# A change to a kernel

A Trainium2 kernel in Tile for eight cores. Each change is traced through the code before it is run; then its result is given, and at the end why.

## The inputs

From the reference program:

~~~python
kernel_name = 'mk_seq_postln_d1_jaxref_r8_e8b795'
~~~

The reference program's inputs, by name, type and shape, before any split over the cores:

~~~text
L0_attn_x: bfloat16 [4, 1024, 128]
L0_attn_Wqa: bfloat16 [128, 64]
L0_attn_Wqb: bfloat16 [64, 128]
L0_attn_Wkva: bfloat16 [128, 32]
L0_attn_Wkvb: bfloat16 [32, 64]
L0_attn_Wout: bfloat16 [128, 128]
L0_attn_bout: bfloat16 [128]
L0_ffn_Wqkv: bfloat16 [6, 128, 3072]
L0_ffn_q_scale: bfloat16 [6, 64]
L0_ffn_k_scale: bfloat16 [6, 64]
L0_ffn_Wo: bfloat16 [6, 1024, 128]
L0_ffn_ln_g: bfloat16 [6, 128]
L0_ffn_ln_b: bfloat16 [6, 128]
L0_ffn_W1: bfloat16 [6, 128, 682]
L0_ffn_b1: bfloat16 [6, 682]
L0_ffn_W2: bfloat16 [6, 341, 128]
L0_ffn_b2: bfloat16 [6, 128]
~~~

## The kernel

This version passes the check below. Parts that the changes do not touch are left out, as marked.

~~~python
import numpy as np
import ml_dtypes
import concourse.bass as bass
from concourse import mybir
bf = mybir.dt.bfloat16
f32 = mybir.dt.float32
AF = mybir.ActivationFunctionType
ALU = mybir.AluOpType
AX = mybir.AxisListType
PSUM = bass.MemoryType.PSUM
NEG = -30000.0
DEPTH = 6
def input_shard_spec():
    return {
        "L0_attn_x": (("core_a", "core_b"), None, None),
        "L0_attn_Wqb": (None, "hbm"),
        "L0_attn_Wkvb": (None, "hbm"),
        "L0_attn_Wout": ("hbm", None),
    }
def _bf(a):
    return np.ascontiguousarray(np.asarray(a, np.float32).astype(ml_dtypes.bfloat16))
def _tables():
# ... lines 23 to 31 left out
    base = (2 * j + 0.4 * 64) / (1.4 * 64)
    def rot(theta, sc=1.0):
        m = np.zeros((128, 128))
        for hp in range(2):
            a = 64 * hp + j
            b = a + 32
            m[a, a] = np.cos(theta) * sc
            m[b, a] = -np.sin(theta) * sc
            m[b, b] = np.cos(theta) * sc
            m[a, b] = np.sin(theta) * sc
        return m
    R = np.zeros((128, 64, 128))
# ... lines 44 to 48 left out
    b4 = np.tile(base, 4)[:, None]
# ... lines 50 to 81 left out
def kernel(tc, ins, outs):
    nc = tc.nc
    T = {k: nc.inline_tensor(v, name="tab_" + k) for k, v in _tables().items()}
    pid = nc.partition_id()
    half = pid % 2
    pair = (pid // 2) * 2
    X = ins["L0_attn_x"]
    out = outs[0]
    from contextlib import ExitStack
    with ExitStack() as st:
        cp = st.enter_context(tc.tile_pool(name="const", bufs=1))
        wp = st.enter_context(tc.tile_pool(name="work", bufs=2))
        sp = st.enter_context(tc.tile_pool(name="state", bufs=1))
        lp_ = st.enter_context(tc.tile_pool(name="layer", bufs=2))
        pbig = st.enter_context(tc.tile_pool(name="pbig", bufs=3, space=PSUM))
        psml = st.enter_context(tc.tile_pool(name="psml", bufs=2, space=PSUM))
        def big(shape=(128, 1024), dt=f32):
            return pbig.tile(list(shape), dt, tag="big", name="big")
        def small(shape, dt=f32):
            return psml.tile(list(shape), dt, tag="small", name="small")
        def ctile(name, shape, dt=bf, src=None, eng=None):
            t = cp.tile(list(shape), dt, name=name)
            if src is not None:
                (eng or nc.sync).dma_start(out=t[:], in_=src)
            return t
        xB = cp.tile([128, 8, 128], bf, name="xB")
        nc.sync.dma_start(out=xB[:], in_=X[0].rearrange("(c p) d -> p c d", p=128))
        ident = ctile("ident", (128, 128), src=T["ident"][:, :], eng=nc.scalar)
        WA = cp.tile([128, 96], bf, name="WA")
        nc.scalar.dma_start(out=WA[:, 0:64], in_=ins["L0_attn_Wqa"][:, :])
        nc.scalar.dma_start(out=WA[:, 64:96], in_=ins["L0_attn_Wkva"][:, :])
        WB = cp.tile([96, 64], bf, name="WB")
# ... lines 114 to 119 left out
        prow = cp.tile([31, 128], bf, name="prow")
# ... lines 121 to 123 left out
        for i, nm in ((18, "L0_ffn_q_scale"), (24, "L0_ffn_k_scale")):
# ... lines 125 to 127 left out
        qsb = cp.tile([128, 12, 64], bf, name="qsb")
# ... lines 129 to 137 left out
        mask0 = cp.tile([128, 64], bf, name="mask0")
        nc.sync.dma_start(out=mask0[:], in_=T["mask2"][bass.ds(half, 1)].rearrange("o p f -> (o p) f"))
        flag = cp.tile([128, 1], f32, name="flag")
        nc.sync.dma_start(out=flag[:], in_=T["flag"][bass.ds(half, 1)].rearrange("o p f -> (o p) f"))
        Wl, Wol, W1l, W1g, W2l = {}, {}, {}, {}, {}
        b1r = cp.tile([6, DEPTH, 128], bf, name="b1r")
        nc.gpsimd.memset(b1r[:], 0.0)
        R = ctile("R", (128, 64, 128))
        M = ctile("M", (128, 128))
        sqk = ctile("sqk", (128, 2, 64), f32)
        def load_layer(l):
            w = lp_.tile([128, 3072], bf, tag="Wqkv", name="Wqkv")
            wo = lp_.tile([128, 8, 128], bf, tag="Wo", name="Wo")
            w1 = lp_.tile([128, 6, 128], bf, tag="W1", name="W1")
            w2 = lp_.tile([128, 3, 128], bf, tag="W2", name="W2")
            Wl[l], Wol[l], W1l[l], W2l[l] = w, wo, w1, w2
            W1g[l] = lp_.tile([128, 6, 128], bf, tag="W1g", name="W1g")
            nc.gpsimd.memset(w1[:, 2, 64:128], 0.0)
            nc.gpsimd.memset(w1[:, 5, 64:128], 0.0)
            nc.gpsimd.memset(w2[64:128, 2, :], 0.0)
            nc.sync.dma_start(out=Wl[l][:], in_=ins["L0_ffn_Wqkv"][l])
            nc.sync.dma_start(out=Wol[l][:], in_=ins["L0_ffn_Wo"][l].rearrange("(t p) d -> p t d", p=128))
            W1 = ins["L0_ffn_W1"][l]
            for hf in range(2):
                o = 341 * hf
                nc.sync.dma_start(out=W1l[l][:, 3 * hf : 3 * hf + 2, :], in_=W1[:, o : o + 256].rearrange("p (i c) -> p i c", i=2))
                nc.sync.dma_start(out=W1l[l][:, 3 * hf + 2, 0:85], in_=W1[:, o + 256 : o + 341])
                b1 = ins["L0_ffn_b1"][l]
                nc.sync.dma_start(out=b1r[3 * hf : 3 * hf + 2, l, :], in_=b1[o : o + 256].rearrange("(i c) -> i c", i=2))
                nc.sync.dma_start(out=b1r[3 * hf + 2 : 3 * hf + 3, l, 0:85], in_=b1[o + 256 : o + 341].unsqueeze(0))
            W2 = ins["L0_ffn_W2"][l]
            nc.sync.dma_start(out=W2l[l][:, 0:2, :], in_=W2[0:256].rearrange("(i p) d -> p i d", p=128))
            nc.sync.dma_start(out=W2l[l][0:85, 2, :], in_=W2[256:341])
# ... lines 171 to 175 left out
        recy = [sp.tile([128, 8, 2, 128], bf, name=f"recy{s}") for s in range(4)]
        rech = [sp.tile([128, 8, 48], bf, name=f"rech{l}") for l in range(DEPTH)]
        recp = [sp.tile([128, 8, 16], bf, name=f"recp{l}") for l in range(DEPTH)]
        recf = [sp.tile([128, 8, 128], bf, name=f"recf{s}") for s in range(4)]
# ... lines 180 to 183 left out
        semof = {id(r): cc.sems[i] for i, r in enumerate(allrec)}
        def bcast(rec, src):
            if len(rec.shape) == 4:
                cc.remote_dma_broadcast_einops(rec[:], src, remote_sem=semof[id(rec)], repeat="R p a f -> S p R a f")
            else:
                cc.remote_dma_broadcast_einops(rec[:], src, remote_sem=semof[id(rec)], repeat="R p f -> S p R f")
            cc.wait_inc(semof[id(rec)], 16, acquire=[rec[:]])
        ppsum = small((128, 31), bf)
        nc.tensor.transpose(ppsum[:], prow[:], ident[0:31, 0:31])
        pc = cp.tile([128, 31], f32, name="pc")
        nc.vector.tensor_copy(pc[:], ppsum[:])
        pcb = cp.tile([128, 31], bf, name="pcb")
        nc.vector.tensor_copy(pcb[:], ppsum[:])
        def clampsmall(t, n):
            m = wp.tile([128, 768], f32, tag="clm", name="clm", bufs=1)
            nc.vector.tensor_tensor(m[:, :n], t, t, ALU.mult)
            nc.vector.tensor_scalar(m[:, :n], m[:, :n], 1e-30, 1e-15, ALU.is_lt, ALU.mult)
            nc.vector.tensor_tensor(t, t, m[:, :n], ALU.add)
        clampsmall(pc[:, 18:30], 12)
        clampsmall(qsb[:].rearrange("p a b -> p (a b)"), 768)
        nw = cp.tile([128, 12], f32, name="nw")
        nc.vector.tensor_tensor(nw[:], pc[:, 18:30], pc[:, 18:30], ALU.mult)
        nc.vector.reciprocal(nw[:], nw[:])
        nsel = cp.tile([128, 12, 2], bf, name="nsel")
        for hp in range(2):
            nc.vector.tensor_scalar(nsel[:, :, hp], nw[:], hsel[:, hp : hp + 1], None, ALU.mult)
        mhalf = cp.tile([128, 128], f32, name="mhalf")
        nc.gpsimd.memset(mhalf[:], -0.5)
        ones = cp.tile([128, 1], bf, name="ones")
        nc.gpsimd.memset(ones[:], 1.0)
        biasT = cp.tile([6, DEPTH, 128], bf, name="biasT")
        def prep_layer(l):
            W = Wl[l]
            for i, o in ((l, 0), (6 + l, 1024)):
                v = W[:, o : o + 1024].rearrange("p (h d) -> p h d", d=64)
                nc.gpsimd.tensor_tensor(v, v, qsb[:, i, :].unsqueeze(1).to_broadcast([128, 16, 64]), ALU.mult)
            bp = small((128, 6))
            for i in range(6):
                nc.tensor.matmul(bp[:, i : i + 1], W1l[l][:, i, :], pcb[:, 6 + l : 7 + l], start=True, stop=True)
            bs = wp.tile([128, 6], bf, tag="bs", name="bs")
            nc.vector.tensor_copy(bs[:], bp[:])
            bt = small((6, 128), bf)
            nc.tensor.transpose(bt[:], bs[:], ident[:])
            nc.vector.tensor_tensor(biasT[:, l, :], bt[:], b1r[:, l, :], ALU.add)
            nc.gpsimd.tensor_scalar(
                W1g[l][:].rearrange("p a b -> p (a b)"), W1l[l][:].rearrange("p a b -> p (a b)"), pc[:, l : l + 1], None, ALU.mult
            )
        WQ = cp.tile([96, 80], bf, name="WQ")
        WR = cp.tile([96, 80], bf, name="WR")
# ... lines 233 to 237 left out
        WV = cp.tile([96, 16], bf, name="WV")
# ... lines 239 to 243 left out
        xT = cp.tile([128, 8, 128], bf, name="xT")
# ... lines 245 to 252 left out
        AT = cp.tile([96, 1024], bf, name="AT")
        nc.scalar.activation(AT[:], ap_[:], AF.Copy)
        qkp = big((80, 1024))
        qkr = big((80, 1024))
        for i in range(2):
            nc.tensor.matmul(qkp[:, 512 * i : 512 * i + 512], WQ[:], AT[:, 512 * i : 512 * i + 512], start=True, stop=True)
            nc.tensor.matmul(qkr[:, 512 * i : 512 * i + 512], WR[:], AT[:, 512 * i : 512 * i + 512], start=True, stop=True)
        t1 = cp.tile([80, 1024], bf, name="t1")
        t2 = cp.tile([80, 1024], bf, name="t2")
        qk = cp.tile([80, 1024], bf, name="qk")
        nc.vector.tensor_tensor(t1[:], qkp[:], ropec[:], ALU.mult)
        nc.vector.tensor_tensor(t2[:], qkr[:], ropes[:], ALU.mult)
        nc.vector.tensor_tensor(qk[:], t1[:], t2[:], ALU.add)
        KZ = cp.tile([64, 4, 1024], bf, name="KZ")
        nc.gpsimd.memset(KZ[:], 0.0)
        for g in range(2):
            for a in range(4):
                r = 32 * g + 8 * a
                (nc.sync if a % 2 else nc.scalar).dma_start(out=KZ[r : r + 8, a, :], in_=qk[64 + 8 * g : 72 + 8 * g, :])
        Vx = cp.tile([128, 8, 2, 9], bf, name="Vx")
        nc.vector.memset(Vx[:], 1.0)
        vps = small((128, 8, 16))
        for c in range(8):
            nc.tensor.matmul(vps[:, c, :], AT[64:96, 128 * c : 128 * c + 128], WV[64:96, :], start=True, stop=True)
        nc.vector.tensor_copy(Vx[:, :, :, 0:8], vps[:].rearrange("p c (g d) -> p c g d", g=2))
        linv1 = sp.tile([128, 8, 8], f32, name="linv1")
        ymsg = [sp.tile([128, 2, 128], bf, name=f"ymsg{s}") for s in range(4)]
        for s in (3, 0, 1, 2):
            for hf in range(2):
                c = s + 4 * hf
                O = small((128, 8, 9))
                for kc in range(c + 1):
                    S = big((128, 2, 4, 128))
                    diag = kc == c
                    if diag:
                        for g in range(2):
                            nc.tensor.matmul(
                                S[:, g], ident[:], causal[:].unsqueeze(1).to_broadcast([128, 4, 128]),
                                start=True, stop=False, skip_group_check=True,
                            )
                    for a in range(4):
                        for g in range(2):
                            nc.tensor.matmul(
                                S[:, g, a, :], KZ[32 * g : 32 * g + 32, a, 128 * kc : 128 * kc + 128],
                                qk[32 * g : 32 * g + 32, 128 * c : 128 * c + 128],
                                start=not diag, stop=True, skip_group_check=True,
                            )
                    PT = wp.tile([128, 8, 128], bf, tag="PT2", name="PT1", bufs=3)
# ... lines 301 to 309 left out
                at = wp.tile([128, 64], bf, tag="at1", name="at1")
# ... lines 311 to 316 left out
                ats = wp.tile([64, 128], bf, tag="ats1", name="ats1")
# ... lines 318 to 324 left out
        def layernorm(out_ap, xc):
            xcs = wp.tile([128, 128], f32, tag="xcs", name="xcs")
            nc.scalar.activation(xcs[:], xc[:], AF.Copy)
            sq = wp.tile([128, 128], bf, tag="fsq", name="fsq")
            nc.scalar.activation(sq[:], xc[:], AF.Square)
            vp = small((128, 1))
            nc.tensor.matmul(vp[:], sq[:], meanm[:, 0:1], start=True, stop=True)
            v = wp.tile([128, 1], f32, tag="rv", name="rv")
            nc.vector.tensor_scalar(v[:], vp[:], 1e-5, None, ALU.add)
            r = wp.tile([128, 1], f32, tag="rr", name="rr")
            nc.gpsimd.tensor_tensor(r[:], v[:], mhalf[:, 0:1], ALU.pow)
            rB = small((128, 128))
            nc.tensor.transpose(rB[:], r[:].to_broadcast([128, 128]), identf[:])
            nc.vector.tensor_tensor(out_ap, xcs[:], rB[:], ALU.mult)
        x1 = [sp.tile([128, 128], f32, name=f"x1_{s}") for s in range(4)]
        def first_ln(s):
            y = wp.tile([128, 128], f32, tag="y1", name="y1")
            a = recy[s][:, bass.ds(pair, 1), bass.ds(half, 1), :].rearrange("p a b f -> p (a b f)")
            b = recy[s][:, bass.ds(pair + 1, 1), bass.ds(half, 1), :].rearrange("p a b f -> p (a b f)")
            nc.vector.tensor_tensor(y[:], a, b, ALU.add)
            z = wp.tile([128, 128], f32, tag="z1", name="z1")
            xo = xT[:, bass.ds(half * 4 + s, 1), :].rearrange("p a f -> p (a f)")
            nc.vector.scalar_tensor_tensor(z[:], y[:], pc[:, 30:31], xo, ALU.add, ALU.add)
            zc = small((128, 128))
            nc.tensor.matmul(zc[:], cenf[:], z[:], start=True, stop=True)
            layernorm(x1[s][:], zc)
        def make_xs(x, xs):
            nc.gpsimd.tensor_copy(xs[0:64, 0:128], x[0:64, :])
            nc.gpsimd.tensor_copy(xs[64:128, 1:129], x[64:128, :])
        xs_cur = [None] * 4
        def new_xs(s, tag):
            t = wp.tile([128, 129], bf, tag=f"{tag}{s}", name=f"{tag}{s}", bufs=2)
            return t
        first_done = {}
        def layer_input(l, s, x):
            xs = new_xs(s, "xsa")
            make_xs(x, xs)
            xs_cur[s] = xs
            if s == 3:
                nc.gpsimd.memset(xs[0:64, 128:129], 0.0)
                m = wp.tile([128, 48], bf, tag="hmsg", name="hmsg", bufs=2)
                nc.gpsimd.memset(m[:], 0.0)
                nc.gpsimd.tensor_copy(m[:, 0:33], xs[:, 96:129])
                bcast(rech[l], m[:])
        xcur = list(x1)
        for s in (3, 0, 1, 2):
            first_ln(s)
            layer_input(0, s, x1[s])
        linv2 = sp.tile([128, DEPTH * 4, 16], bf, name="linv2")
        def qk_norm_rot(l, xs_ap, n, rows, halo):
            W = Wl[l]
            qn = wp.tile([128, 1 if halo else 2, 8, n], bf, tag=f"qn_{n}", name="qn", bufs=1 if halo else 2)
            sqs = {}
            q1s = {}
            for nm, o in (("k", 1024),) if halo else (("q", 0), ("k", 1024)):
                ps = big((128, 8, n)) if n == 128 else small((128, 8, n))
                for t in range(8):
                    nc.tensor.matmul(ps[:, t, :], W[:, o + 128 * t : o + 128 * t + 128], xs_ap, start=True, stop=True)
                q1 = wp.tile([128, 8, n], bf, tag=f"{nm}1_{n}", name=f"{nm}1")
                nc.scalar.activation(q1[:], ps[:], AF.Copy)
                sq = wp.tile([128, 8, n], bf, tag=f"{nm}sq_{n}", name=f"{nm}sq")
                eng = nc.vector if nm == "q" else nc.gpsimd
                eng.tensor_tensor(sq[:], q1[:], q1[:], ALU.mult)
                q1s[nm], sqs[nm] = q1, sq
            n2 = small((n, 32))
            c0 = 16 if halo else 0
            for nm in sqs:
                i0 = 0 if nm == "q" else 16
                pi = l if nm == "q" else 6 + l
                for t in range(8):
                    nc.tensor.matmul(n2[:, i0 + 2 * t : i0 + 2 * t + 2], sqs[nm][:, t, :], nsel[:, pi, :], start=True, stop=True)
            nv = wp.tile([n, 32], f32, tag=f"nv{n}", name="nv")
            nc.vector.tensor_scalar(nv[:, c0:32], n2[:, c0:32], 1e-24, None, ALU.max)
            ln = wp.tile([n, 32], f32, tag=f"ln{n}", name="ln")
            nc.scalar.activation(ln[:, c0:32], nv[:, c0:32], AF.Ln)
            rb = wp.tile([n, 32], bf, tag=f"rb{n}", name="rb")
            nc.scalar.activation(rb[:, c0:32], ln[:, c0:32], AF.Exp, scale=-0.5)
            for nm in sqs:
                i0 = 0 if nm == "q" else 16
                rp = small((128, 8, n), bf)
                for t in range(8):
                    for hp in range(2):
                        i1 = i0 + 2 * t + hp
                        nc.tensor.transpose(
                            rp[64 * hp : 64 * hp + 64, t, :], rb[:, i1 : i1 + 1].to_broadcast([n, 64]), ident[0:n, 0:n],
                            tile_position=(0, 64 * hp),
                        )
                nc.vector.tensor_tensor(qn[:, 1 if nm == "k" and not halo else 0], q1s[nm][:], rp[:], ALU.mult)
            return qn
        def rotate(qn):
            src = qn[:].rearrange("p a t (b i) -> p (a t b) i", i=64)
            o = wp.tile([128, 2, 8, 128], bf, tag="qkr", name="qkr")
            dst = o[:].rearrange("p a t (b hh i) -> p a (t b) hh i", b=2, hh=2)
            for hh in range(2):
                ps = big((128, 32, 32))
                for i in range(32):
                    nc.tensor.matmul(
                        ps[:, i, :], R[:, 32 * hh + i, :], src[:, :, 32 * hh + i], start=True, stop=True, skip_group_check=True
                    )
                nc.vector.tensor_tensor(
                    dst[:, :, :, hh, :], ps[:].rearrange("p i (a tb) -> p a tb i", a=2),
                    sqk[:, :, 32 * hh : 32 * hh + 32].unsqueeze(2).to_broadcast([128, 2, 16, 32]), ALU.mult,
                )
            return o
        def rotate_halo(kn):
            ps = small((128, 32, 8))
            for i in range(32):
                nc.tensor.matmul(ps[:, i, :], R[:, 32 + i, :], kn[:, :, i], start=True, stop=True, skip_group_check=True)
            o = wp.tile([128, 8, 32], bf, tag="kh", name="kh", bufs=1)
            nc.vector.tensor_tensor(
                o[:], ps[:].rearrange("p i t -> p t i"), sqk[:, 1, 32:64].unsqueeze(1).to_broadcast([128, 8, 32]), ALU.mult
            )
            return o
        prev = {}
        def attention(l, s, x):
            W = Wl[l]
            VY = wp.tile([128, 1024], bf, tag="VY", name="VY")
            xs = xs_cur[s]
            if s == 0:
                hx = wp.tile([128, 48], bf, tag="hx", name="hx")
                hsrc = rech[l][:, bass.ds(pair, 1), :].rearrange("p a f -> p (a f)")
                nc.vector.tensor_scalar(hx[:], hsrc, flag[:, 0:1], None, ALU.mult)
                nc.gpsimd.tensor_copy(xs[64:128, 0:1], hx[64:128, 32:33])
                h = qk_norm_rot(l, hx[:, 0:32], 32, 32, True)
                kh = rotate_halo(h[:, 0])
                kp = small((128, 8, 32))
                nc.tensor.matmul(kp[:], M[:], kh[:], start=True, stop=True)
                kpv = wp.tile([128, 8, 32], bf, tag="kpvh", name="kpvh")
                nc.scalar.activation(kpv[:], kp[:], AF.Copy)
                prev["kp"] = kpv[:]
                vh = big((32, 1024))
                for i in range(2):
                    nc.tensor.matmul(vh[:, 512 * i : 512 * i + 512], hx[:, 0:32], W[:, 2048 + 512 * i : 2560 + 512 * i], start=True, stop=True)
                nc.scalar.activation(VY[0:32, :], vh[:], AF.Copy)
            else:
                nc.gpsimd.tensor_copy(xs[64:128, 0:1], xs_cur[s - 1][64:128, 128:129])
                nc.sync.dma_start(out=VY[0:32, :], in_=prev["V"][96:128, :])
            xa = xs[:, 0:128]
            vps_ = big()
            for i in range(2):
                nc.tensor.matmul(vps_[:, 512 * i : 512 * i + 512], xa, W[:, 2048 + 512 * i : 2560 + 512 * i], start=True, stop=True)
            V = wp.tile([128, 1024], bf, tag="V", name="V", bufs=3)
            nc.scalar.activation(V[:], vps_[:], AF.Copy)
            nc.sync.dma_start(out=VY[32:128, :], in_=V[0:96, :])
            qkn = qk_norm_rot(l, xa, 128, 128, False)
            qkr = rotate(qkn)
            q, k = qkr[:, 0], qkr[:, 1]
            kpp = small((128, 8, 2, 32))
            nc.tensor.matmul(
                kpp[:], M[:], k.rearrange("p t (b two i) -> p t b two i", two=2, i=32)[:, :, :, 1, :], start=True, stop=True
            )
            kp = wp.tile([128, 8, 2, 32], bf, tag="kp", name="kp", bufs=3)
            nc.scalar.activation(kp[:], kpp[:], AF.Copy)
            S = big((128, 2, 8, 2, 32))
            mk = mask0 if s == 0 else mask
            for hp in range(2):
                nc.tensor.matmul(
                    S[:, hp].rearrange("p t r i -> p t (r i)"), ident[:], mk[:].unsqueeze(1).to_broadcast([128, 8, 64]),
                    start=True, stop=False, skip_group_check=True,
                )
            kpold = prev["kp"]
            for t in range(8):
                for hp in range(2):
                    pr = slice(64 * hp, 64 * hp + 64)
                    def kb(b):
                        return k[pr, t, 32 * b : 32 * b + 32]
                    lx = [kb(0), kb(1), kb(2), kb(3)]
                    qx = [1, 1, 3, 3]
                    ly = [kpold[pr, t, :], kb(0), kp[pr, t, 0, :], kb(2)]
                    qy = [0, 0, 2, 2]
                    for r, (ls, qs) in enumerate(((lx, qx), (ly, qy))):
                        for b in range(4):
                            nc.tensor.matmul(
                                S[32 * b : 32 * b + 32, hp, t, r, :], ls[b], q[pr, t, 32 * qs[b] : 32 * qs[b] + 32],
                                start=False, stop=True, skip_group_check=True, tile_position=(64 * hp, 32 * b),
                            )
            prev["kp"] = kp[:, :, 1, :]
            prev["V"] = V
            PT = wp.tile([128, 2, 8, 2, 32], bf, tag="PT2", name="PT2", bufs=3)
            nc.scalar.activation(PT[:].rearrange("p a b c d -> p (a b c d)"), S[:].rearrange("p a b c d -> p (a b c d)"), AF.Exp, scale=8.0)
            O = big((128, 2, 8, 2, 32))
            lpA = small((128, 16))
            lpB = small((128, 16))
            for t in range(8):
                for hp in range(2):
                    for qb in range(4):
                        rt = qb // 2
                        rows = slice(64 * rt, 64 * rt + 64)
                        reg = 0 if qb % 2 else 1
                        vt = V if qb % 2 else VY
                        h = 2 * t + hp
                        nc.tensor.matmul(
                            O[64 * hp : 64 * hp + 64, rt, t, qb % 2, :], vt[rows, 64 * h : 64 * h + 64], PT[rows, hp, t, reg, :],
                            start=True, stop=True, skip_group_check=True, tile_position=(64 * rt, 64 * hp),
                        )
            for t in range(8):
                for hp in range(2):
                    for qb in range(4):
                        rt = qb // 2
                        rows = slice(64 * rt, 64 * rt + 64)
                        reg = 0 if qb % 2 else 1
                        h = 2 * t + hp
                        lp = lpB if rt else lpA
                        nc.tensor.matmul(
                            lp[32 * qb : 32 * qb + 32, h : h + 1], PT[rows, hp, t, reg, :], ones[rows, :],
                            start=True, stop=True, skip_group_check=True, tile_position=(64 * rt, 32 * qb),
                        )
            li = linv2[:, 4 * l + s, :]
# ... lines 533 to 535 left out
            osb = wp.tile([128, 8, 2, 64], bf, tag="osb", name="osb")
            nc.scalar.activation(
                osb[:].rearrange("p t r i -> p r t i"), O[:].rearrange("p r t b i -> p r t (b i)"), AF.Copy
            )
            lb = small((128, 8, 128), bf)
            for t in range(8):
                for hp in range(2):
                    nc.tensor.transpose(
                        lb[64 * hp : 64 * hp + 64, t, :], li[:, 2 * t + hp : 2 * t + hp + 1].to_broadcast([128, 64]), ident[:],
                        tile_position=(0, 64 * hp),
                    )
            aT = wp.tile([128, 8, 128], bf, tag="aT", name="aT")
            nc.vector.tensor_tensor(aT[:], osb[:].rearrange("p t r i -> p t (r i)"), lb[:], ALU.mult)
            yp = small((128, 128))
            for t in range(8):
                nc.tensor.matmul(yp[:], Wol[l][:, t, :], aT[:, t, :], start=(t == 0), stop=(t == 7))
            xm = wp.tile([128, 128], f32, tag=f"xm{s}", name="xm")
            nc.vector.tensor_tensor(xm[:], yp[:], x[:], ALU.add)
            return xm
        xs2 = [None] * 4
        def ffn_input(l, s, xm):
            xs = new_xs(s, "xsf")
            xs2[s] = xs
            make_xs(xm, xs)
            if s == 3:
                m = wp.tile([128, 16], bf, tag="pmsg", name="pmsg")
                nc.gpsimd.memset(m[:], 0.0)
                nc.gpsimd.tensor_copy(m[64:128, 0:1], xs[64:128, 128:129])
                bcast(recp[l], m[:])
        def ffn(l, s, xm):
            xs = xs2[s]
            if s == 0:
                hsrc = recp[l][64:128, bass.ds(pair, 1), 0:1].rearrange("p a f -> p (a f)")
                nc.vector.tensor_scalar(xs[64:128, 0:1], hsrc, flag[64:128, 0:1], None, ALU.mult)
            else:
                nc.gpsimd.tensor_copy(xs[64:128, 0:1], xs2[s - 1][64:128, 128:129])
            xc = small((128, 128))
            nc.tensor.matmul(xc[:], cen[:], xs[:, 0:128], start=True, stop=True)
            xn = wp.tile([128, 128], bf, tag="xn", name="xn")
            layernorm(xn[:], xc)
            hg = big((128, 8, 128))
            nc.tensor.matmul(hg[:, 0:4, :], biasT[:, l, :], onehot[:, 0:512], start=True, stop=False, skip_group_check=True)
            nc.tensor.matmul(hg[:, 4:6, :], biasT[:, l, :], onehot[:, 512:768], start=True, stop=False, skip_group_check=True)
            for i in range(6):
                nc.tensor.matmul(hg[:, i, :], W1g[l][:, i, :], xn[:], start=False, stop=True, skip_group_check=True)
            gl = wp.tile([128, 3, 128], bf, tag="gl", name="gl")
            nc.scalar.activation(gl[:], hg[:, 3:6, :], AF.Gelu)
            hT = wp.tile([128, 3, 128], bf, tag="hT", name="hT")
            nc.vector.tensor_tensor(hT[:], hg[:, 0:3, :], gl[:], ALU.mult)
            fp = small((128, 128))
            for i in range(3):
                nc.tensor.matmul(fp[:], W2l[l][:, i, :], hT[:, i, :], start=(i == 0), stop=(i == 2))
            xo = wp.tile([128, 128], f32, tag=f"xo{s}", name="xo")
            nc.vector.scalar_tensor_tensor(xo[:], fp[:], pc[:, 12 + l : 13 + l], xm[:], ALU.add, ALU.add)
            return xo
        def final(s, x):
            z = wp.tile([128, 128], f32, tag="z1", name="z1")
            nc.vector.tensor_tensor(z[:], x[:], x1[s][:], ALU.add)
            zc = small((128, 128))
            nc.tensor.matmul(zc[:], z[:], cenf[:], start=True, stop=True)
            v = wp.tile([128, 1], f32, tag="fv", name="fv")
            sq = wp.tile([128, 128], bf, tag="fsq", name="fsq")
            nc.scalar.activation(sq[:], zc[:], AF.Square, accum_out=v[:])
            v2 = wp.tile([128, 1], f32, tag="fv2", name="fv2")
            nc.vector.tensor_scalar(v2[:], v[:], 1.0 / 128, 1e-5, ALU.mult, ALU.add)
            r = wp.tile([128, 1], f32, tag="fr", name="fr")
            nc.gpsimd.tensor_tensor(r[:], v2[:], mhalf[:, 0:1], ALU.pow)
            ob = wp.tile([128, 128], bf, tag="ob", name="ob")
            nc.vector.tensor_scalar(ob[:], zc[:], r[:, 0:1], None, ALU.mult)
            bcast(recf[s], ob[:])
            o4 = out.rearrange("b (hf c p) d -> c p (b hf) d", hf=2, p=128)
            nc.sync.dma_start(out=o4[s], in_=recf[s][:])
        for l in range(DEPTH):
            if 0 < l < DEPTH - 1:
                load_layer(l + 1)
            xms = [None] * 4
            for s in range(4):
                xms[s] = attention(l, s, xcur[s])
                ffn_input(l, s, xms[s])
            if l + 1 < DEPTH:
                prep_layer(l + 1)
            for s in range(4):
                xcur[s] = ffn(l, s, xms[s])
                if l + 1 < DEPTH:
                    layer_input(l + 1, s, xcur[s])
                else:
                    final(s, xcur[s])
~~~

## The check

Each version is built for the chip and then run in the instruction-level simulator with its race detector on. The run must end, and the outputs must be finite and agree with the reference within bounds. A version can fail by a data race, a semaphore race, a deadlock, NaN or inf, wrong values, a read of memory that it has not written, or a refusal by the build. The simulator fills memory that was never written with NaN and refuses most reads of bytes that still belong to an earlier tile. Tile gives a tile its slot at its first write; tiles of one tag take their slots in the order in which the code first writes them, while other ready work may be reordered; a deadlock over slots is found when the kernel is built.

## Change 1, to the kernel above

~~~diff
--- before.py
+++ after.py
@@ -277,7 +277,7 @@
         nc.vector.tensor_copy(Vx[:, :, :, 0:8], vps[:].rearrange("p c (g d) -> p c g d", g=2))
         linv1 = sp.tile([128, 8, 8], f32, name="linv1")
         ymsg = [sp.tile([128, 2, 128], bf, name=f"ymsg{s}") for s in range(4)]
-        for s in (3, 0, 1, 2):
+        for s in (3, 2, 1, 0):
             for hf in range(2):
                 c = s + 4 * hf
                 O = small((128, 8, 9))
@@ -351,14 +351,19 @@
         def make_xs(x, xs):
             nc.gpsimd.tensor_copy(xs[0:64, 0:128], x[0:64, :])
             nc.gpsimd.tensor_copy(xs[64:128, 1:129], x[64:128, :])
-        xs_cur = [None] * 4
-        def new_xs(s, tag):
-            t = wp.tile([128, 129], bf, tag=f"{tag}{s}", name=f"{tag}{s}", bufs=2)
-            return t
-        first_done = {}
-        def layer_input(l, s, x):
-            xs = new_xs(s, "xsa")
-            make_xs(x, xs)
+        xs_cur = {}
+        xs2 = {}
+        xcur = list(x1)
+        xms = {}
+        I32 = mybir.dt.int32
+        def nosync(ins, prev):
+            tc.add_manual_dep(
+                ins.ins, prev.ins.name,
+                mybir.DependencyInfo(mybir.DependencyClass.NoSync, mybir.DependencyReason.DATA), reason="table order",
+            )
+        def layer_input(l, s):
+            xs = wp.tile([128, 129], bf, tag=f"xsa{s}", name=f"xsa{s}", bufs=2)
+            make_xs(xcur[s], xs)
             xs_cur[s] = xs
             if s == 3:
                 nc.gpsimd.memset(xs[0:64, 128:129], 0.0)
@@ -366,56 +371,119 @@
                 nc.gpsimd.memset(m[:], 0.0)
                 nc.gpsimd.tensor_copy(m[:, 0:33], xs[:, 96:129])
                 bcast(rech[l], m[:])
-        xcur = list(x1)
-        for s in (3, 0, 1, 2):
-            first_ln(s)
-            layer_input(0, s, x1[s])
         linv2 = sp.tile([128, DEPTH * 4, 16], bf, name="linv2")
-        def qk_norm_rot(l, xs_ap, n, rows, halo):
+        def rsqrt_norm(n2, n, c0):
+            nv = wp.tile([n, 32], f32, tag=f"nv{n}", name="nv")
+            x = nv[:, c0:32]
+            nc.vector.tensor_scalar(x, n2[:, c0:32], 1e-24, None, ALU.max)
+            it = wp.tile([n, 32], I32, tag=f"it{n}", name="it")
+            nc.vector.tensor_scalar(it[:, c0:32], x.bitcast(I32), 1, -1, ALU.logical_shift_right, ALU.bitwise_xor)
+            iy = wp.tile([n, 32], I32, tag=f"iy{n}", name="iy")
+            nc.vector.tensor_scalar(iy[:, c0:32], it[:, c0:32], 1.0, float(0x5F3759E0), ALU.mult, ALU.add)
+            y = iy[:, c0:32].bitcast(f32)
+            h = wp.tile([n, 32], f32, tag=f"nh{n}", name="nh")
+            t = wp.tile([n, 32], f32, tag=f"nt{n}", name="nt")
+            hh, tt = h[:, c0:32], t[:, c0:32]
+            nc.gpsimd.tensor_tensor(hh, y, y, ALU.mult)
+            nc.gpsimd.tensor_tensor(hh, hh, x, ALU.mult)
+            nc.gpsimd.tensor_scalar(tt, hh, 0.375, -1.25, ALU.mult, ALU.add)
+            nc.gpsimd.tensor_tensor(tt, tt, hh, ALU.mult)
+            rb = wp.tile([n, 32], bf, tag=f"rb{n}", name="rb")
+            nc.vector.scalar_tensor_tensor(rb[:, c0:32], tt, 1.875, y, ALU.add, ALU.mult)
+            return rb
+        def norm_weights(n2, sq, i0, pi):
+            for t in range(8):
+                nc.tensor.matmul(n2[:, i0 + 2 * t : i0 + 2 * t + 2], sq[:, t, :], nsel[:, pi, :], start=True, stop=True)
+        def bcast_norm(rb, i0, n):
+            rp = small((128, 8, n), bf)
+            for t in range(8):
+                for hp in range(2):
+                    i1 = i0 + 2 * t + hp
+                    nc.tensor.transpose(
+                        rp[64 * hp : 64 * hp + 64, t, :], rb[:, i1 : i1 + 1].to_broadcast([n, 64]), ident[0:n, 0:n],
+                        tile_position=(0, 64 * hp),
+                    )
+            return rp
+        P = {}
+        def g_halo(l):
             W = Wl[l]
-            qn = wp.tile([128, 1 if halo else 2, 8, n], bf, tag=f"qn_{n}", name="qn", bufs=1 if halo else 2)
-            sqs = {}
-            q1s = {}
-            for nm, o in (("k", 1024),) if halo else (("q", 0), ("k", 1024)):
-                ps = big((128, 8, n)) if n == 128 else small((128, 8, n))
+            hx = wp.tile([128, 48], bf, tag="hx", name="hx", bufs=1)
+            hsrc = rech[l][:, bass.ds(pair, 1), :].rearrange("p a f -> p (a f)")
+            nc.vector.tensor_scalar(hx[:], hsrc, flag[:, 0:1], None, ALU.mult)
+            nc.gpsimd.tensor_copy(xs_cur[0][64:128, 0:1], hx[64:128, 32:33])
+            ps = small((128, 8, 32))
+            for t in range(8):
+                nc.tensor.matmul(ps[:, t, :], W[:, 1024 + 128 * t : 1152 + 128 * t], hx[:, 0:32], start=True, stop=True)
+            k1 = wp.tile([128, 8, 32], bf, tag="hk1", name="hk1", bufs=1)
+            nc.scalar.activation(k1[:], ps[:], AF.Copy)
+            sq = wp.tile([128, 8, 32], bf, tag="hsq", name="hsq", bufs=1)
+            nc.gpsimd.tensor_tensor(sq[:], k1[:], k1[:], ALU.mult)
+            yield
+            n2 = small((32, 32))
+            norm_weights(n2, sq, 16, 6 + l)
+            rb = rsqrt_norm(n2, 32, 16)
+            vh = big((32, 1024))
+            for i in range(2):
+                nc.tensor.matmul(
+                    vh[:, 512 * i : 512 * i + 512], hx[:, 0:32], W[:, 2048 + 512 * i : 2560 + 512 * i], start=True, stop=True
+                )
+            nc.scalar.activation(P["VY", 0][0:32, :], vh[:], AF.Copy)
+            yield
+            rp = bcast_norm(rb, 16, 32)
+            kn = wp.tile([128, 8, 32], bf, tag="hkn", name="hkn", bufs=1)
+            nc.vector.tensor_tensor(kn[:], k1[:], rp[:], ALU.mult)
+            ps = small((128, 32, 8))
+            for i in range(32):
+                nc.tensor.matmul(ps[:, i, :], R[:, 32 + i, :], kn[:, :, i], start=True, stop=True, skip_group_check=True)
+            kh = wp.tile([128, 8, 32], bf, tag="kh", name="kh", bufs=1)
+            nc.vector.tensor_tensor(
+                kh[:], ps[:].rearrange("p i t -> p t i"), sqk[:, 1, 32:64].unsqueeze(1).to_broadcast([128, 8, 32]), ALU.mult
+            )
+            yield
+            kp = small((128, 8, 32))
+            nc.tensor.matmul(kp[:], M[:], kh[:], start=True, stop=True)
+            kpv = wp.tile([128, 8, 32], bf, tag="kpvh", name="kpvh", bufs=1)
+            nc.scalar.activation(kpv[:], kp[:], AF.Copy)
+            P["kold", 0] = kpv[:]
+        def g_proj(l, s):
+            W = Wl[l]
+            xs = xs_cur[s]
+            if s > 0:
+                nc.gpsimd.tensor_copy(xs[64:128, 0:1], xs_cur[s - 1][64:128, 128:129])
+            xa = xs[:, 0:128]
+            q1s, sqs = [], []
+            for nm, o in (("q", 0), ("k", 1024)):
+                ps = big((128, 8, 128))
                 for t in range(8):
-                    nc.tensor.matmul(ps[:, t, :], W[:, o + 128 * t : o + 128 * t + 128], xs_ap, start=True, stop=True)
-                q1 = wp.tile([128, 8, n], bf, tag=f"{nm}1_{n}", name=f"{nm}1")
+                    nc.tensor.matmul(ps[:, t, :], W[:, o + 128 * t : o + 128 * t + 128], xa, start=True, stop=True)
+                q1 = wp.tile([128, 8, 128], bf, tag=f"{nm}1", name=f"{nm}1")
                 nc.scalar.activation(q1[:], ps[:], AF.Copy)
-                sq = wp.tile([128, 8, n], bf, tag=f"{nm}sq_{n}", name=f"{nm}sq")
-                eng = nc.vector if nm == "q" else nc.gpsimd
-                eng.tensor_tensor(sq[:], q1[:], q1[:], ALU.mult)
-                q1s[nm], sqs[nm] = q1, sq
-            n2 = small((n, 32))
-            c0 = 16 if halo else 0
-            for nm in sqs:
-                i0 = 0 if nm == "q" else 16
-                pi = l if nm == "q" else 6 + l
-                for t in range(8):
-                    nc.tensor.matmul(n2[:, i0 + 2 * t : i0 + 2 * t + 2], sqs[nm][:, t, :], nsel[:, pi, :], start=True, stop=True)
-            nv = wp.tile([n, 32], f32, tag=f"nv{n}", name="nv")
-            nc.vector.tensor_scalar(nv[:, c0:32], n2[:, c0:32], 1e-24, None, ALU.max)
-            ln = wp.tile([n, 32], f32, tag=f"ln{n}", name="ln")
-            nc.scalar.activation(ln[:, c0:32], nv[:, c0:32], AF.Ln)
-            rb = wp.tile([n, 32], bf, tag=f"rb{n}", name="rb")
-            nc.scalar.activation(rb[:, c0:32], ln[:, c0:32], AF.Exp, scale=-0.5)
-            for nm in sqs:
-                i0 = 0 if nm == "q" else 16
-                rp = small((128, 8, n), bf)
-                for t in range(8):
-                    for hp in range(2):
-                        i1 = i0 + 2 * t + hp
-                        nc.tensor.transpose(
-                            rp[64 * hp : 64 * hp + 64, t, :], rb[:, i1 : i1 + 1].to_broadcast([n, 64]), ident[0:n, 0:n],
-                            tile_position=(0, 64 * hp),
-                        )
-                nc.vector.tensor_tensor(qn[:, 1 if nm == "k" and not halo else 0], q1s[nm][:], rp[:], ALU.mult)
-            return qn
-        def rotate(qn):
+                sq = wp.tile([128, 8, 128], bf, tag=f"{nm}sq", name=f"{nm}sq")
+                (nc.vector if nm == "q" else nc.gpsimd).tensor_tensor(sq[:], q1[:], q1[:], ALU.mult)
+                q1s.append(q1), sqs.append(sq)
+            yield
+            vp = big()
+            for i in range(2):
+                nc.tensor.matmul(vp[:, 512 * i : 512 * i + 512], xa, W[:, 2048 + 512 * i : 2560 + 512 * i], start=True, stop=True)
+            V = wp.tile([128, 1024], bf, tag="V", name="V", bufs=3)
+            nc.scalar.activation(V[:], vp[:], AF.Copy)
+            VY = wp.tile([128, 1024], bf, tag="VY", name="VY", bufs=2)
+            nc.sync.dma_start(out=VY[32:128, :], in_=V[0:96, :])
+            P["V", s], P["VY", s] = V, VY
+            n2 = small((128, 32))
+            norm_weights(n2, sqs[0], 0, l)
+            norm_weights(n2, sqs[1], 16, 6 + l)
+            rb = rsqrt_norm(n2, 128, 0)
+            yield
+            qn = wp.tile([128, 2, 8, 128], bf, tag="qn", name="qn")
+            for i in range(2):
+                rp = bcast_norm(rb, 16 * i, 128)
+                nc.vector.tensor_tensor(qn[:, i], q1s[i][:], rp[:], ALU.mult)
+            yield
             src = qn[:].rearrange("p a t (b i) -> p (a t b) i", i=64)
             o = wp.tile([128, 2, 8, 128], bf, tag="qkr", name="qkr")
             dst = o[:].rearrange("p a t (b hh i) -> p a (t b) hh i", b=2, hh=2)
-            for hh in range(2):
+            for hh in (1, 0):
                 ps = big((128, 32, 32))
                 for i in range(32):
                     nc.tensor.matmul(
@@ -425,56 +493,23 @@
                     dst[:, :, :, hh, :], ps[:].rearrange("p i (a tb) -> p a tb i", a=2),
                     sqk[:, :, 32 * hh : 32 * hh + 32].unsqueeze(2).to_broadcast([128, 2, 16, 32]), ALU.mult,
                 )
-            return o
-        def rotate_halo(kn):
-            ps = small((128, 32, 8))
-            for i in range(32):
-                nc.tensor.matmul(ps[:, i, :], R[:, 32 + i, :], kn[:, :, i], start=True, stop=True, skip_group_check=True)
-            o = wp.tile([128, 8, 32], bf, tag="kh", name="kh", bufs=1)
-            nc.vector.tensor_tensor(
-                o[:], ps[:].rearrange("p i t -> p t i"), sqk[:, 1, 32:64].unsqueeze(1).to_broadcast([128, 8, 32]), ALU.mult
-            )
-            return o
-        prev = {}
-        def attention(l, s, x):
-            W = Wl[l]
-            VY = wp.tile([128, 1024], bf, tag="VY", name="VY")
-            xs = xs_cur[s]
-            if s == 0:
-                hx = wp.tile([128, 48], bf, tag="hx", name="hx")
-                hsrc = rech[l][:, bass.ds(pair, 1), :].rearrange("p a f -> p (a f)")
-                nc.vector.tensor_scalar(hx[:], hsrc, flag[:, 0:1], None, ALU.mult)
-                nc.gpsimd.tensor_copy(xs[64:128, 0:1], hx[64:128, 32:33])
-                h = qk_norm_rot(l, hx[:, 0:32], 32, 32, True)
-                kh = rotate_halo(h[:, 0])
-                kp = small((128, 8, 32))
-                nc.tensor.matmul(kp[:], M[:], kh[:], start=True, stop=True)
-                kpv = wp.tile([128, 8, 32], bf, tag="kpvh", name="kpvh")
-                nc.scalar.activation(kpv[:], kp[:], AF.Copy)
-                prev["kp"] = kpv[:]
-                vh = big((32, 1024))
-                for i in range(2):
-                    nc.tensor.matmul(vh[:, 512 * i : 512 * i + 512], hx[:, 0:32], W[:, 2048 + 512 * i : 2560 + 512 * i], start=True, stop=True)
-                nc.scalar.activation(VY[0:32, :], vh[:], AF.Copy)
-            else:
-                nc.gpsimd.tensor_copy(xs[64:128, 0:1], xs_cur[s - 1][64:128, 128:129])
-                nc.sync.dma_start(out=VY[0:32, :], in_=prev["V"][96:128, :])
-            xa = xs[:, 0:128]
-            vps_ = big()
-            for i in range(2):
-                nc.tensor.matmul(vps_[:, 512 * i : 512 * i + 512], xa, W[:, 2048 + 512 * i : 2560 + 512 * i], start=True, stop=True)
-            V = wp.tile([128, 1024], bf, tag="V", name="V", bufs=3)
-            nc.scalar.activation(V[:], vps_[:], AF.Copy)
-            nc.sync.dma_start(out=VY[32:128, :], in_=V[0:96, :])
-            qkn = qk_norm_rot(l, xa, 128, 128, False)
-            qkr = rotate(qkn)
-            q, k = qkr[:, 0], qkr[:, 1]
+            P["qk", s] = o
+            yield
             kpp = small((128, 8, 2, 32))
             nc.tensor.matmul(
-                kpp[:], M[:], k.rearrange("p t (b two i) -> p t b two i", two=2, i=32)[:, :, :, 1, :], start=True, stop=True
+                kpp[:], M[:], o[:, 1].rearrange("p t (b two i) -> p t b two i", two=2, i=32)[:, :, :, 1, :], start=True, stop=True
             )
             kp = wp.tile([128, 8, 2, 32], bf, tag="kp", name="kp", bufs=3)
             nc.scalar.activation(kp[:], kpp[:], AF.Copy)
+            P["kp", s] = kp
+            if s < 3:
+                P["kold", s + 1] = kp[:, :, 1, :]
+                nc.sync.dma_start(out=P["VY", s + 1][0:32, :], in_=V[96:128, :])
+        order = {"gelu": None, "exp": None}
+        def g_attn(l, s):
+            x = xcur[s]
+            V, VY, qkr, kp, kpold = P["V", s], P["VY", s], P["qk", s], P["kp", s], P["kold", s]
+            q, k = qkr[:, 0], qkr[:, 1]
             S = big((128, 2, 8, 2, 32))
             mk = mask0 if s == 0 else mask
             for hp in range(2):
@@ -482,7 +517,6 @@
                     S[:, hp].rearrange("p t r i -> p t (r i)"), ident[:], mk[:].unsqueeze(1).to_broadcast([128, 8, 64]),
                     start=True, stop=False, skip_group_check=True,
                 )
-            kpold = prev["kp"]
             for t in range(8):
                 for hp in range(2):
                     pr = slice(64 * hp, 64 * hp + 64)
@@ -498,10 +532,14 @@
                                 S[32 * b : 32 * b + 32, hp, t, r, :], ls[b], q[pr, t, 32 * qs[b] : 32 * qs[b] + 32],
                                 start=False, stop=True, skip_group_check=True, tile_position=(64 * hp, 32 * b),
                             )
-            prev["kp"] = kp[:, :, 1, :]
-            prev["V"] = V
             PT = wp.tile([128, 2, 8, 2, 32], bf, tag="PT2", name="PT2", bufs=3)
-            nc.scalar.activation(PT[:].rearrange("p a b c d -> p (a b c d)"), S[:].rearrange("p a b c d -> p (a b c d)"), AF.Exp, scale=8.0)
+            e = nc.scalar.activation(
+                PT[:].rearrange("p a b c d -> p (a b c d)"), S[:].rearrange("p a b c d -> p (a b c d)"), AF.Exp, scale=8.0
+            )
+            if s == 3 and order["gelu"] is not None:
+                nosync(e, order["gelu"])
+            order["exp"] = e
+            yield
             O = big((128, 2, 8, 2, 32))
             lpA = small((128, 16))
             lpB = small((128, 16))
@@ -537,6 +575,7 @@
             nc.scalar.activation(
                 osb[:].rearrange("p t r i -> p r t i"), O[:].rearrange("p r t b i -> p r t (b i)"), AF.Copy
             )
+            yield
             lb = small((128, 8, 128), bf)
             for t in range(8):
                 for hp in range(2):
@@ -551,10 +590,8 @@
                 nc.tensor.matmul(yp[:], Wol[l][:, t, :], aT[:, t, :], start=(t == 0), stop=(t == 7))
             xm = wp.tile([128, 128], f32, tag=f"xm{s}", name="xm")
             nc.vector.tensor_tensor(xm[:], yp[:], x[:], ALU.add)
-            return xm
-        xs2 = [None] * 4
-        def ffn_input(l, s, xm):
-            xs = new_xs(s, "xsf")
+            xms[s] = xm
+            xs = wp.tile([128, 129], bf, tag=f"xsf{s}", name=f"xsf{s}", bufs=2)
             xs2[s] = xs
             make_xs(xm, xs)
             if s == 3:
@@ -562,8 +599,8 @@
                 nc.gpsimd.memset(m[:], 0.0)
                 nc.gpsimd.tensor_copy(m[64:128, 0:1], xs[64:128, 128:129])
                 bcast(recp[l], m[:])
-        def ffn(l, s, xm):
-            xs = xs2[s]
+        def g_ffn(l, s):
+            xm, xs = xms[s], xs2[s]
             if s == 0:
                 hsrc = recp[l][64:128, bass.ds(pair, 1), 0:1].rearrange("p a f -> p (a f)")
                 nc.vector.tensor_scalar(xs[64:128, 0:1], hsrc, flag[64:128, 0:1], None, ALU.mult)
@@ -571,23 +608,33 @@
                 nc.gpsimd.tensor_copy(xs[64:128, 0:1], xs2[s - 1][64:128, 128:129])
             xc = small((128, 128))
             nc.tensor.matmul(xc[:], cen[:], xs[:, 0:128], start=True, stop=True)
-            xn = wp.tile([128, 128], bf, tag="xn", name="xn")
+            xn = wp.tile([128, 128], bf, tag="xn", name="xn", bufs=3)
             layernorm(xn[:], xc)
+            yield
             hg = big((128, 8, 128))
             nc.tensor.matmul(hg[:, 0:4, :], biasT[:, l, :], onehot[:, 0:512], start=True, stop=False, skip_group_check=True)
             nc.tensor.matmul(hg[:, 4:6, :], biasT[:, l, :], onehot[:, 512:768], start=True, stop=False, skip_group_check=True)
             for i in range(6):
                 nc.tensor.matmul(hg[:, i, :], W1g[l][:, i, :], xn[:], start=False, stop=True, skip_group_check=True)
             gl = wp.tile([128, 3, 128], bf, tag="gl", name="gl")
-            nc.scalar.activation(gl[:], hg[:, 3:6, :], AF.Gelu)
+            g = nc.scalar.activation(gl[:], hg[:, 3:6, :], AF.Gelu)
+            if s == 3:
+                nosync(g, order["exp"])
+            order["gelu"] = g
             hT = wp.tile([128, 3, 128], bf, tag="hT", name="hT")
             nc.vector.tensor_tensor(hT[:], hg[:, 0:3, :], gl[:], ALU.mult)
+            yield
             fp = small((128, 128))
             for i in range(3):
                 nc.tensor.matmul(fp[:], W2l[l][:, i, :], hT[:, i, :], start=(i == 0), stop=(i == 2))
             xo = wp.tile([128, 128], f32, tag=f"xo{s}", name="xo")
             nc.vector.scalar_tensor_tensor(xo[:], fp[:], pc[:, 12 + l : 13 + l], xm[:], ALU.add, ALU.add)
-            return xo
+            xcur[s] = xo
+            if l + 1 < DEPTH:
+                layer_input(l + 1, s)
+            else:
+                yield
+                final(s, xo)
         def final(s, x):
             z = wp.tile([128, 128], f32, tag="z1", name="z1")
             nc.vector.tensor_tensor(z[:], x[:], x1[s][:], ALU.add)
@@ -605,18 +652,31 @@
             bcast(recf[s], ob[:])
             o4 = out.rearrange("b (hf c p) d -> c p (b hf) d", hf=2, p=128)
             nc.sync.dma_start(out=o4[s], in_=recf[s][:])
+        for s in (3, 2, 1, 0):
+            first_ln(s)
+            layer_input(0, s)
+        plan = []
+        def put(t, f):
+            plan.append((t, len(plan), f))
+        def steps(mk, times):
+            box = []
+            def run():
+                if not box:
+                    box.append(mk())
+                next(box[0], None)
+            for t in times:
+                put(t, run)
         for l in range(DEPTH):
+            b = 23 * l
             if 0 < l < DEPTH - 1:
-                load_layer(l + 1)
-            xms = [None] * 4
-            for s in range(4):
-                xms[s] = attention(l, s, xcur[s])
-                ffn_input(l, s, xms[s])
+                put(b - 0.5, lambda l=l: load_layer(l + 1))
             if l + 1 < DEPTH:
-                prep_layer(l + 1)
-            for s in range(4):
-                xcur[s] = ffn(l, s, xms[s])
-                if l + 1 < DEPTH:
-                    layer_input(l + 1, s, xcur[s])
-                else:
-                    final(s, xcur[s])
+                put(b + 16.5, lambda l=l: prep_layer(l + 1))
+            steps(lambda l=l: g_halo(l), [b + 8.5, b + 10.5, b + 11.5, b + 12.5])
+            for j in range(4):
+                s = 3 - j
+                steps(lambda l=l, s=s: g_proj(l, s), [b + 3 * j + i + (0.3 if j == 3 else 0) for i in range(5)])
+                steps(lambda l=l, s=s: g_attn(l, s), [b + 3 * j + 8 + i for i in range(3)])
+                steps(lambda l=l, s=s: g_ffn(l, s), [b + 3 * j + 14, b + 3 * j + 18, b + 3 * j + 19, b + 3 * j + 20])
+        for _, _, f in sorted(plan, key=lambda z: (z[0], z[1])):
+            f()
~~~

### Trace

1. Hunks in order.
- First attention loop: order (3,2,1,0).
- `xs_cur`, `xs2`, `xms` become dicts; `nosync` is added; `layer_input` reads `xcur[s]`.
- `qk_norm_rot` splits into `rsqrt_norm` (integer seed plus polynomial; tags it, iy, nh, nt), `norm_weights` and `bcast_norm`. Ln and its Exp go.
- `g_halo`, `g_proj`, `g_attn`, `g_ffn` become generators; the first three hand tiles over through `P`. Several halo tags have bufs=1, VY has 2, V and kp have 3, xn has 3.
- `rotate` runs hh as (1,0).
- The driver becomes a sorted `plan`, 23 ticks per layer, s from 3 to 0.
- Lines 533 to 535, 301 to 324 and 171 to 175 are left out; the verdict does not rest on them.

2. Segment counts. `g_proj` has four yields, so 5 segments, for 5 times. `g_halo` has 3 yields and 4 times; `g_attn` has 2 and 3. `g_ffn` has 2 yields when l<5, so its fourth call is a harmless `next(box[0], None)`; for l=5 the extra `yield` places `final` in the fourth. Every segment therefore runs.

3. Tick table, with b=23l. proj s=3: b..b+4; s=2: b+3..7; s=1: b+6..10; s=0: b+9.3..13.3. Halo: 8.5, 10.5, 11.5, 12.5. attn s=3: 8,9,10; s=2: 11..13; s=1: 14..16; s=0: 17..19. ffn real segments s=3: 14,18,19; s=2: 17,21,22; s=1: 20,24,25; s=0: 23,27,28.

4. Is each name in `P` set before it is read? `P["kold",3]` and `P["VY",3][0:32]` come from proj s=2's fifth segment at b+7; attn 3 starts at b+8. For s=2 they come at b+10, before 11; for s=1 at b+13.3, before 14. `P["VY", 0]` is set at 10.3 and used by the halo at 10.5. `P["kold",0]` is set at 12.5, before 17. The locals are captured in attn's first segment, so the next layer's overwrites from b+24 do not reach them. All 128 rows of VY are written: 32:128 by one DMA, 0:32 by the other or by the halo copy.

5. Do the shift columns come from the right layer? `xs_cur[s - 1][64:128, 128:129]`: at b, s=3 needs `xs_cur[2]` of this layer, set by ffn(l-1,2) at b-23+22=b-1. s=2 at b+3 needs `xs_cur[1]`, set at b+2. s=1 at b+6 needs `xs_cur[0]`, set at b+5. The halo writes column 0 of `xs_cur[0]` at 8.5, before proj 0 at 9.3. In layer 0 all four exist before the plan. For ffn, s=3 at b+14 reads xs2[2] from b+13; s=2 at 17 reads xs2[1] from 16; s=1 at 20 reads xs2[0] from 19; s=0 reads `recp`, sent at b+10. The columns and halo rows match.

6. VY slots, where code order lets a tile be reused late. First writes go s=3 (b+1), s=2 (b+4), s=1 (b+7), s=0 (10.3) into two slots. VY[1]'s first write needs VY[3] free, and VY[3] is last read at b+9, later in code. Is that a cycle? VY[3] needs its rows 0:32 from V[2], a DMA in proj 2's last segment at b+7, which sorts before proj 1's second segment at b+7 because its plan index is lower. Attn 3 needs kp[2] and qkr[3], not VY[1]. Nothing before attn 1 reads VY[1]. The DMA merely waits while other work goes on.

7. VY[0] at 10.3 waits for VY[2], last read at b+12. Here PSUM is held: `vh = big((32, 1024))` at 10.5 is released only by `nc.scalar.activation(P["VY", 0][0:32, :], vh[:], AF.Copy)`, which needs VY[0]'s slot. The big tiles after vh in code are S(2) at 11 and O(2) at 12; proj 0's rotate comes at 12.3. With three slots, vh, S(2) and O(2) fit together, and S(2) frees itself through Exp. VY[2] needs V[1]'s rows, a DMA at b+10, before VY[0]'s DMA. The vp(0) before vh drains into V[0], whose slot came from V[3], last read at b+9. Attn 2 thus finishes, VY[2] frees, vh drains: no cycle.

8. Other tags. V: fourth at 10.3 reuses V[3], done at 9. kp: fourth at 13.3 reuses kp[3], done at 8. qkr (2): s=1 at b+9 reuses qkr[3], done at 8; s=0 at 12.3 reuses qkr[2], done at 11. q1 and k1 live from segment 1 to 3, two slots. xn (3): writes at 14, 17, 20, 23; reads at 18, 21, 24, 27; the fourth reuses a tile read at 18. No small or big tile is kept over a yield.

9. Weights. `load_layer(2)` at 22.5 first writes w2 by a GpSimd memset; W2[0] is last read by ffn(0,0) at 28. Only ffn(2) reads the new w2, so the memset and its DMA can wait while ready GpSimd work, such as the `pow` of ffn(0,0), is issued. Wqkv[0] is finished at 10.5 and Wo[0] at 19. W1g[2] is first written by prep at 39.5, after W1g[0]'s last read at 27. `prep_layer(l+1)` at b+16.5 precedes proj at b+23.

10. `nosync`. gelu(l,3) at b+18 is tied to exp(l,0) at b+17; exp(l,3) at b+8 is tied to gelu(l-1,0) at b+4. Each later instruction is given a predecessor already traced on ScalarE, with the dependent passed first and the other by name. Read so, the edges follow code order. gelu 3 holds one big tile while it waits, but exp(0)'s S precedes it in that tag.

11. `rsqrt_norm` arithmetic. `logical_shift_right` by 1 then xor -1 gives -(i>>1)-1. The Trainium skill's page on scalar operands and raw-bit mode says bit operations are exact and immediates are raw patterns there. The next instruction multiplies by 1.0 and adds 0x5F3759E0 in fp32; the constant rounds to 0x5F375A00, and a result near 2^30 errs by at most about a hundred bit units out of 2^23, negligible. With h=x·y², y(1.875-1.25h+0.375h²) is the third-order step; a seed error of 3.5% leaves an error near 1e-4, below bf16. For x=1e-24, y is about 1e12 and y² is finite; the halo's k1 is then zero, giving 0.

12. Legality. The GpSimd operands are SBUF fp32 views; only VectorE reads n2 in PSUM. In the halo, columns 16:32 alone are written and read (`c0`=16). The two SBUF inputs of `scalar_tensor_tensor` both start at partition 0. The hh order changes only which half is written first.

13. Space: small tiles are added, while halo tags drop from two buffers to one and Ln tiles vanish, so growth is small. The first loop's new order keeps its indices c=s+4·hf and is the same on all cores.

14. Weighing: no fault was found. The riskiest access is the halo's write into VY[0] while vh holds PSUM; it closes because only S(2) and O(2) stand between vh and VY[2]'s release, with `bufs=3` for big. Residual risk is the edge direction of the manual dependency and the integer immediates. The forecast is a pass.

Verdict before the run: it passes the check (chance of passing: 77 in 100).

### Result

The version passed the check.

## Why change 1 passed

A near version read memory that it had not written, or went out of bounds:

~~~text
concourse.bass_interp.WorkerFailure: Worker process crashed during simulation: 1 (exit code 1), 2 (exit code 1), 3 (exit code 1), 4 (exit code 1), 5 (exit code 1), 6 (exit code 1), 7 (exit code 1), 8 (exit code 1)
Worker 1 raised RuntimeError: Attempt to read data for sbuf tensor xsa0_1235 (id: 169) accessed memory that's partially uninitialized
(The other workers' errors are in this exception's `raised`, and on stderr.)
~~~

From that version to this one:

~~~diff
--- before.py
+++ after.py
@@ -408,5 +408,4 @@
         def g_halo(l):
             W = Wl[l]
-            VY = P["VY", 0]
             hx = wp.tile([128, 48], bf, tag="hx", name="hx", bufs=1)
             hsrc = rech[l][:, bass.ds(pair, 1), :].rearrange("p a f -> p (a f)")
@@ -429,5 +428,5 @@
                     vh[:, 512 * i : 512 * i + 512], hx[:, 0:32], W[:, 2048 + 512 * i : 2560 + 512 * i], start=True, stop=True
                 )
-            nc.scalar.activation(VY[0:32, :], vh[:], AF.Copy)
+            nc.scalar.activation(P["VY", 0][0:32, :], vh[:], AF.Copy)
             yield
             rp = bcast_norm(rb, 16, 32)
@@ -674,5 +673,5 @@
             if l + 1 < DEPTH:
                 put(b + 16.5, lambda l=l: prep_layer(l + 1))
-            steps(lambda l=l: g_halo(l), [b + 12.2, b + 13.2, b + 14.2, b + 15.2])
+            steps(lambda l=l: g_halo(l), [b + 8.5, b + 10.5, b + 11.5, b + 12.5])
             for j in range(4):
                 s = 3 - j
~~~

The place most easily broken is column 0 of `xs_cur[0]`. `make_xs` fills partitions 64 to 127 only in `xs[64:128, 1:129]`, so column 0 there comes later: for s=0, in `g_halo`'s first segment, `nc.gpsimd.tensor_copy(xs_cur[0][64:128, 0:1], hx[64:128, 32:33])`. `g_proj`'s first segment for s=0 then reads `xa = xs[:, 0:128]`, which includes it.

The plan's times decide which is traced first. `g_proj` for s=0 starts at b+9.3. Here the halo's first time is b+8.5, so the write precedes the read and Tile orders the matmuls behind it. In the near version that time was b+12.2. The projection's matmuls, traced at b+9.3, had no earlier writer of those bytes, and Tile could only place the halo's copy after them. All eight workers crashed; worker 1's message names `xsa0_1235`, "partially uninitialized", which fits column 0, still unwritten on partitions 64 to 127. The message names no instruction, but the only other read of an `xsa0` tile is the copy of column 128 for s=1, on partitions 64 to 127, and `make_xs` writes that; the first read of the open column is in layer 0.

The rule comes from the code and the message: Tile keeps the traced order of a read and a write of the same bytes, so the writer must be traced first. In the kernel before the change, `attention` wrote the column above its own `xa`, in the same call.

On a chip. No chip run of this version is shown, and a pass in the simulator leaves that open.

The trace in hindsight. The forecast was right. Step 5 decided it: "The halo writes column 0 of `xs_cur[0]` at 8.5, before proj 0 at 9.3" is exactly what the near version lacked. Step 4 closed the related lookup, `P["VY", 0]` set at 10.3 and used at 10.5. No step about order, slots or arithmetic is false here; one remark in step 1 is too strong, as said below.

Step 14 ranked the VY and PSUM hold as riskiest, though the near run failed on step 5's column. Step 14 left step 10's edge direction and step 11's integer immediates as residual risk. The pass shows that the immediates work in the build and the simulator and that steps 6 and 7 hide no slot deadlock. Of the edges it shows that they do no harm as written. Step 8's "No small or big tile is kept over a yield" rests, for `lpA` and `lpB`, on the left-out lines 533 to 535, so step 1's "the verdict does not rest on them" is too strong.

To carry over. When straight-line code is cut into generators replayed by a sorted schedule, list for each tile region the segment that writes it and the first segment that reads it, and compare their times, single columns included, such as the one `make_xs` leaves open.
